# A change to a kernel

A Trainium2 kernel in raw Bass. Each change is traced through the code before it is run; then its result is given, and at the end why.

## The inputs

From the reference program:

~~~python
kernel_name = 'mk_xattn_ffn_d1_seqx_r4_6cc75c'
~~~

The reference program's inputs, by name, type and shape:

~~~text
x: float32 [4, 512, 512]
ctx_2048: float32 [4, 1601, 512]
L0_xattn_q_w: float32 [512, 512]
L0_xattn_q_b: float32 [512]
L0_xattn_k_w: float32 [512, 512]
L0_xattn_k_b: float32 [512]
L0_xattn_v_w: float32 [512, 512]
L0_xattn_v_b: float32 [512]
L0_xattn_k_img_w: float32 [512, 512]
L0_xattn_k_img_b: float32 [512]
L0_xattn_v_img_w: float32 [512, 512]
L0_xattn_v_img_b: float32 [512]
L0_xattn_o_w: float32 [512, 512]
L0_xattn_o_b: float32 [512]
L0_xattn_norm_q_w: float32 [512]
L0_xattn_norm_k_w: float32 [512]
L0_xattn_norm_k_img_w: float32 [512]
L0_ffn_router_w: float32 [32, 512]
L0_ffn_e_bias: float32 [32]
L0_ffn_W_gate: float32 [32, 512, 256]
L0_ffn_W_up: float32 [32, 512, 256]
L0_ffn_W_down: float32 [32, 256, 512]
L0_ffn_shared_gate: float32 [512, 512]
L0_ffn_shared_up: float32 [512, 512]
L0_ffn_shared_down: float32 [512, 512]
~~~

## The kernel

This version passes the check below. Parts that the changes do not touch are left out, as marked.

~~~python
from contextlib import ExitStack
import numpy as np
import concourse.bass as bass
from concourse import mybir
ALU = mybir.AluOpType
ACT = mybir.ActivationFunctionType
F32 = mybir.dt.float32
F16 = mybir.dt.float16
U32 = mybir.dt.uint32
P = 128
BASE = 16512
B, L, D = 4, 512, 512
T = B * L
NC = D // P
HEADS, HD = 16, 32
NG = HEADS // 4
TXT, IMG = 1344, 257
KT = 13
KPAD = KT * P
MIX = TXT // P
SPLIT = TXT - MIX * P
LAST = TXT + IMG - (KT - 1) * P
QT = L // P
WS = 256.0
SHIFT = 16.0
SCALE = 1.0 / float(np.sqrt(HD))
ORDER = [KT - 2, KT - 1, MIX] + list(range(MIX))
SAFE = 1e20
ODD = 1e30
KV_SLOT = [0, 1, 2, 3, 4, 5, 6, 7, 9, 11, 13, 15, 16]
Q_SLOT = [8, 10, 12, 14]
SLOTS = KT + QT
O_SLOT = [6, 7, 10, 11]
KV_AT = {s: k for k, s in enumerate(KV_SLOT)}
Q_AT = {s: j for j, s in enumerate(Q_SLOT)}
STEPS = NG * KT
UNITS = 2 * STEPS
PROBS = 4
ADDS = 9
PRODUCT_SUMS = 2
SEL_BANK = [(4, 5), (1, 3), (6, 7), (4, 5)]
GATE_BANK, FLAG_BANK = 0, 2
HALF = L // 2
NORM_SLOT = [8, 9, 12, 13]
LOW_SLOT = [9, 10, 13, 14]
E, TOPK, CAP, I = 32, 4, 80, 256
GRP, TOPG = 8, 3
NT = T // P
I2 = 512
NI = I2 // P
TROW = D + E
DUMMY = P
BIG = 1000.0
RING = 12
GATHERS = 6
ONEHOTS = 3
RSCALE = 2.5
WQ, WK, WV, WKI, WVI, WO = range(6)
OB, KB, KW, QB, QW = 0, 1, 3, 5, 6
SG, SU, SD = range(3)
class Memory:
    def __init__(self, nc):
        def at(name, offset, shape, dt):
            return nc.alloc_sbuf_tensor_at(name, shape, dt, offset=BASE + offset)
        KB_ = 1024
# ... lines 66 to 111 left out
        self.before = at("before", 206 * KB_ + 512, [P, P], F16)
# ... lines 113 to 130 left out
def attention_program(nc, m, d, x1_dram, x2_dram, table, out, s_turned, s_xr):
    with ExitStack() as ctx:
        def event(name):
            return ctx.enter_context(nc.semaphore(name))
# ... lines 135 to 145 left out
        def halves(at):
            return work[:, at * D:(at + 1) * D].bitcast(F16).rearrange("p (s n) -> p s n", s=2)
# ... lines 148 to 165 left out
        W_ORDER = (WKI, WVI, WK, WV, WQ, WO)
# ... lines 167 to 179 left out
        NUM, DEN = 6, 7
# ... lines 181 to 189 left out
        k_mm, v_mm = event("k_mm"), event("v_mm")
        k_raw, k_sq, k_var, k_rin = event("k_raw"), event("k_sq"), event("k_var"), event("k_rin")
        k_norm, k_hi, k_lo = event("k_norm"), event("k_hi"), event("k_lo")
        k_out, v_out = [event("k_out0"), event("k_out1")], event("v_out")
        d_link, p_link = event("d_link"), event("p_link")
# ... lines 195 to 213 left out
        def upto(eng, sem, n):
            if n > 0:
                eng.wait_ge(sem, n)
        def slot(bb, i):
            return bb * SLOTS + i + 1
        def kvn(bb, k):
            return bb * KT + k + 1
        def xn(bb, j):
            return bb * QT + j + 1
        def keys_turned(eng, bb, i):
            eng.wait_ge(k_out[i % 2], 16 * (bb * ((SLOTS + 1) // 2 if i % 2 == 0 else SLOTS // 2) + i // 2 + 1))
        def rows_turned(eng, sem, bb, j):
            eng.wait_ge(sem[j % 2], 16 * (bb * QT // 2 + j // 2 + 1))
        def gn(bb, g):
            return bb * NG + g + 1
        def step(bb, s):
            return bb * STEPS + s + 1
        def unit(bb, u):
            return bb * UNITS + u + 1
        def added(bb, g, a):
            return (bb * NG + g) * ADDS + a + 1 - PRODUCT_SUMS * (bb // B)
        def weights(p, k):
            return 7 * p + k + 1
        def value_bank(k):
            return NUM if k == KT - 1 else 2 + k % 2
        def rows_of(n):
            return LAST if n == 1 else P
        def loads(bb, k):
            return bb * ((KT + 1) // 2 if k % 2 == 0 else KT // 2) + k // 2 + 1
        def passes(p):
            return [(p * B + b, b) for b in range(B)]
        def out_batch(bb):
            return bb - (1 if bb >= B else 0)
        @block.sync
        def _(sp):
            def load_ctx(bb, b, k):
                sp.dma_start(raw[:, k % 2, :], d["ctx"][b * KT + k]).then_inc(s_raw[k % 2], 16)
            def load_weight(w):
                sp.dma_start(wstage[w], d["w6"][w]).then_inc(s_w[w], 16)
            def load_vec(k, n, s):
                sp.dma_start(vec[:, k, :], d[n].partition_broadcast(P)).then_inc(s, 16)
            def load_x(bb, b):
                sp.dma_start(xraw, d["x"][b * L:(b + 1) * L, :].rearrange("(j p) n -> p j n", p=P)).then_inc(s_x, 16)
            def first_loads(bb, b):
                sp.wait_ge(c_lo, kvn(bb - 1, KT - 2))
                load_ctx(bb, b, 1)
                sp.wait_ge(c_lo, kvn(bb - 1, KT - 1))
                load_ctx(bb, b, 0)
            def residual(q, b, j):
                if j >= 2:
                    sp.wait_ge(n_norm, xn(q, j - 2))
                upto(sp, s_st[j % 2], 16 * ((q * QT + j) // 2))
                sp.dma_start(xres[j % 2], d["x"][b * L + j * P:b * L + (j + 1) * P, :]).then_inc(s_xres[j % 2], 16)
            def store(q, b, j):
                sp.wait_ge(o_out, xn(q, j))
                sp.dma_start(x1_dram[b * L + j * P:b * L + (j + 1) * P, :], xres[j % 2]).then_inc(s_st[j % 2], 16)
            def store_norm(q, b, j):
                sp.wait_ge(n_norm, xn(q, j))
                sp.dma_start(table[b * L + j * P:b * L + (j + 1) * P, 0:D], xn2[j % 2]).then_inc(s_tab[j % 2], 16)
            def turn_key(bb, i):
                sp.wait_ge(k_lo, slot(bb, i))
                if i in Q_AT:
                    j = Q_AT[i]
# ... lines 277 to 282 left out
            def turn_x(bb, j):
                sp.wait_ge(x_lo, xn(bb, j))
                sp.dma_start_transpose(xt[:, j, :].rearrange("p (a k) -> p a k", k=P),
                                       xs[j % 2].rearrange("p s n -> p (s n)")).then_inc(x_out[j % 2], 16)
            def turn_out(q, j):
                sp.wait_ge(n_lo, xn(q, j))
                upto(sp, s_x2[j % 2], 16 * ((q * QT + j) // 2))
                sp.dma_start_transpose(x2st[j % 2].rearrange("p (a k) -> p a k", k=P),
                                       xs2[j % 2].rearrange("p s n -> p (s n)")).then_inc(n_out[j % 2], 16)
            def store_turned(q, b, j):
                rows_turned(sp, n_out, q, j)
                sp.dma_start(x2_dram[b * L + j * P:b * L + (j + 1) * P, :], x2st[j % 2]).then_inc(s_x2[j % 2], 16)
# ... lines 295 to 306 left out
            def one_pass(p):
# ... lines 308 to 319 left out
                for bb, b in passes(p):
# ... lines 321 to 325 left out
                    if b > 0:
                        load_x(bb, b)
                    for i in range(SLOTS):
                        if b == 0 and i == 1:
                            load_x(bb, b)
# ... lines 331 to 367 left out
                    if b + 1 < B:
                        first_loads(bb + 1, b + 1)
                    turn_key(bb, SLOTS - 1)
                bb, b = passes(p)[-1]
                sp.wait_ge(k_mm, slot(bb, SLOTS - 1))
                sp.wait_ge(v_mm, kvn(bb, KT - 1))
                for i in range(3):
# ... lines 375 to 386 left out
            sp.end_ifs()
        @block.gpsimd
        def _(pool):
            pool.memset(ident[:, :], 0.0).then_inc(s_i0, 1)
            pool.wait_ge(s_i0, 1)
            pool.affine_select(out=ident[:, :], in_=ident[:, :], pattern=[[-1, P]], compare_op=ALU.not_equal, fill=1.0,
                               base=0, channel_multiplier=1).then_inc(s_const, 1)
            pool.memset(mhalf, -0.5).then_inc(s_const, 1)
            pool.memset(one, 1.0).then_inc(s_const, 1)
            pool.wait_ge(s_const, 3)
            def key_scale(bb, i):
                pool.wait_ge(k_sq, slot(bb, i))
                pool.tensor_scalar(rtmp, ssq[i % 2], 1.0 / D, 1e-6, ALU.mult, ALU.add).then_inc(k_var, 1)
                pool.wait_ge(k_var, slot(bb, i))
                upto(pool, k_norm, slot(bb, i) - 2)
                pool.tensor_tensor(rin[i % 2], rtmp, mhalf, ALU.pow).then_inc(k_rin, 1)
            pool_steps = [0]
            def own(ins):
                pool_steps[0] += 1
                ins.then_inc(p_link, 1)
                pool.wait_ge(p_link, pool_steps[0])
            def x_scale(bb, j):
                pool.wait_ge(x_mv, xn(bb, j))
                own(pool.tensor_scalar(rs2, mv[:, 1:2], 1.0, 1e-5, ALU.mult, ALU.add))
                pool.tensor_tensor(rs, rs2, mhalf, ALU.pow).then_inc(x_rs, 1)
            def out_scale(q, j):
                pool.wait_ge(n_mv, xn(q, j))
                own(pool.tensor_scalar(rs2n, mvn[j % 2][:, 1:2], 1.0, 1e-5, ALU.mult, ALU.add))
                upto(pool, n_norm, xn(q, j) - 2)
                pool.tensor_tensor(rsn[j % 2], rs2n, mhalf, ALU.pow).then_inc(n_rs, 1)
            def add_bias(q, j):
                if q == 0 and j == 0:
                    pool.wait_ge(s_vo, 64)
                pool.wait_ge(s_xres[j % 2], 16 * (q * QT // 2 + j // 2 + 1))
                pool.tensor_tensor(xres[j % 2], xres[j % 2], vec[:, OB, :], ALU.add).then_inc(o_bias, 1)
            def one_pass(p):
                for bb, b in passes(p):
                    for i in range(SLOTS):
                        if i in (3, 5, 7, 9):
                            x_scale(bb, (i - 3) // 2)
                        key_scale(bb, i)
                        if b > 0 and i in O_SLOT:
                            add_bias(out_batch(bb - 1), O_SLOT.index(i))
                        if b > 0 and i - 1 in O_SLOT:
                            out_scale(out_batch(bb - 1), O_SLOT.index(i - 1))
                bb, b = passes(p)[-1]
                pool.wait_ge(s_xr, 16 * (p + 1))
                pool.wait_ge(a_den, gn(bb, NG - 1))
                for j in range(QT):
                    pool.tensor_tensor(m.x1_last[:, j, :], m.x1_last[:, j, :], vec[:, OB, :], ALU.add).then_inc(l_bias, 1)
            one_pass(0)
            pool.wait_ge(f_flag, 1)
            with pool.If(pool.value_load(flag[0:1, 0:1], min_val=0, max_val=1) > 0):
                one_pass(1)
            pool.end_ifs()
        @block.scalar
        def _(act):
            def first_weight_high(p):
                act.wait_ge(s_w[WKI], 16 * (p + 1))
                for half in range(2):
                    cols = slice(half * 2 * D, (half + 1) * 2 * D)
                    act.activation(wts[:, WKI, 0, cols], wstage[WKI][:, cols], ACT.Copy, scale=WS).then_inc(w_hi, 1)
            def weight_high(p, w):
                act.wait_ge(s_w[w], 16 * (p + 1))
                act.activation(wts[:, w, 0, :], wstage[w], ACT.Copy, scale=WS).then_inc(w_hi, 1)
            def ctx_high(bb, k):
                act.wait_ge(s_raw[k % 2], 16 * loads(bb, k))
                upto(act, v_mm, kvn(bb, k) - 3 if k >= 3 else 0)
                act.copy(hl[k % 3][:, 0, :], raw[:, k % 2, :]).then_inc(c_hi, 1)
            def value_out(bb, k):
                act.wait_ge(v_mm, kvn(bb, k))
                if bb % B == 0 and k == 5:
                    act.wait_ge(w_lo, weights(bb // B, 5))
                if bb == 0 and k == 9:
                    act.wait_ge(w_lo, weights(0, 6))
                act.activation(vals[:, ORDER[k], :], ps[:, value_bank(k), :], ACT.Copy, scale=1.0 / WS).then_inc(v_out, 1)
            def key_high(bb, i):
                act.wait_ge(k_norm, slot(bb, i))
                if i >= 2:
                    keys_turned(act, bb, i - 2)
                act.copy(stack[i % 2][:, 0, :], kraw[i % 2]).then_inc(k_hi, 1)
            def key_square(bb, i):
                act.wait_ge(k_raw, slot(bb, i))
                upto(act, k_var, slot(bb, i) - 2)
                act.activation(junk, kraw[i % 2], ACT.Square, accum_out=ssq[i % 2]).then_inc(k_sq, 1)
            def x_high(bb, j):
                act.wait_ge(x_norm, xn(bb, j))
                if j >= 2:
                    rows_turned(act, x_out, bb, j - 2)
                act.copy(xs[j % 2][:, 0, :], xnorm).then_inc(x_hi, 1)
            def out_high(q, g):
                act.wait_ge(a_at, gn(q, g))
                act.copy(attn[:, g, 0, :], nums[:, g, 0, :]).then_inc(a_hi, 1)
            def norm_high(q, j):
                act.wait_ge(n_norm, xn(q, j))
                if j >= 2:
                    rows_turned(act, n_out, q, j - 2)
                act.copy(xs2[j % 2][:, 0, :], xn2[j % 2]).then_inc(n_hi, 1)
            def project(p, bb, b):
                q = out_batch(bb - 1) if b else None
                if bb > 0:
                    act.wait_ge(a_av, step(bb - 1, STEPS - 2))
                    if b > 0:
                        act.wait_ge(a_sum, added(bb - 1, NG - 1, ADDS - 2))
                        act.wait_ge(a_den, gn(bb - 1, NG - 2))
                    else:
                        act.wait_ge(a_den, gn(bb - 1, NG - 1))
                for i in range(SLOTS):
                    if i + 1 in KV_AT and (b > 0 or i != 1):
                        ctx_high(bb, KV_AT[i + 1])
                    if i >= 2 and i - 2 in KV_AT:
                        value_out(bb, KV_AT[i - 2])
                    if i >= 1:
                        key_high(bb, i - 1)
                    if b > 0 and 2 <= i < 2 + NG:
                        out_high(q, i - 2)
                    if i in (4, 6, 8, 10):
                        x_high(bb, (i - 4) // 2)
                    if b == 0 and i == 0:
                        weight_high(p, WK)
                        ctx_high(bb, 2)
                    key_square(bb, i)
                    if b == 0 and i == 0:
                        weight_high(p, WV)
                    if b == 0 and i == 4:
                        weight_high(p, WQ)
                    if bb == 0 and i == 7:
                        weight_high(p, WO)
                    if b > 0 and i in NORM_SLOT:
                        norm_high(q, NORM_SLOT.index(i))
                value_out(bb, KT - 2)
                key_high(bb, SLOTS - 1)
                if bb >= B:
                    value_out(bb, KT - 1)
            def exponentials(bb, b):
                if b > 0:
                    for j in range(2):
                        for sem in (s_st, s_tab, s_x2):
                            act.wait_ge(sem[j], 16 * ((out_batch(bb - 1) + 1) * QT // 2))
                for s in range(STEPS):
                    n = s % KT
                    g = s // KT
                    rows = rows_of(n)
                    act.wait_ge(a_sc, step(bb, s))
                    if s >= PROBS:
                        a = s - PROBS
                        m = a % KT
                        act.wait_ge(a_av, step(bb, a + 1 if m == 2 else a))
                        if m >= 3:
                            act.wait_ge(a_sum, added(bb, a // KT, max(m - 4, 0)))
                    for half in range(2):
                        u = 2 * s + half
                        pair = (u + 2) % 3
                        act.activation(prob[0:rows, s % PROBS, 2 * half:2 * half + 2, :],
                                       ps[0:rows, 2 * pair:2 * pair + 2, :], ACT.Exp, scale=SCALE).then_inc(a_exp, 1)
                    if bb < B and s == 0:
                        value_out(bb, KT - 1)
            def one_pass(p):
                for bb, b in passes(p):
                    if b == 0:
                        ctx_high(bb, 0)
                        first_weight_high(p)
                        weight_high(p, WVI)
                    project(p, bb, b)
                    if p == 1:
                        act.wait_ge(m_row, bb - B + 1)
                    exponentials(bb, b)
            one_pass(0)
            act.wait_ge(a_rcp, B)
            act.activation(junk, rcp[:, :], ACT.Copy, accum_out=chk[:, 0, B - 1:B]).then_inc(f_chk, 1)
            act.wait_ge(f_flag, 1)
            with act.If(act.value_load(flag[0:1, 0:1], min_val=0, max_val=1) > 0):
                one_pass(1)
            act.end_ifs()
        @block.vector
        def _(dve):
            dve_steps = [0]
            def own(ins):
                dve_steps[0] += 1
                ins.then_inc(d_link, 1)
                return dve_steps[0]
            def first_weight_low(p):
                for half in range(2):
                    cols = slice(half * 2 * D, (half + 1) * 2 * D)
                    dve.wait_ge(w_hi, 7 * p + half + 1)
                    dve.scalar_tensor_tensor(wts[:, WKI, 1, cols], wstage[WKI][:, cols], WS, wts[:, WKI, 0, cols],
                                             ALU.mult, ALU.subtract).then_inc(w_lo, 1)
            def weight_low(p, w):
                dve.wait_ge(w_hi, weights(p, W_ORDER.index(w) + 1))
                dve.scalar_tensor_tensor(wts[:, w, 1, :], wstage[w], WS, wts[:, w, 0, :], ALU.mult,
                                         ALU.subtract).then_inc(w_lo, 1)
            def ctx_low(bb, k):
                dve.wait_ge(c_hi, kvn(bb, k))
                dve.tensor_tensor(hl[k % 3][:, 1, :], raw[:, k % 2, :], hl[k % 3][:, 0, :],
                                  ALU.subtract).then_inc(c_lo, 1)
            def ctx_high(bb, k):
                dve.wait_ge(s_raw[k % 2], 16 * loads(bb, k))
                dve.tensor_copy(hl[k % 3][:, 0, :], raw[:, k % 2, :]).then_inc(c_hi, 1)
            def key_raw(bb, i):
                dve.wait_ge(k_mm, slot(bb, i))
                bank = ps[:, i % 2, :]
                if i in Q_AT:
                    parts = [(0, P, QB)]
                elif KV_AT[i] == 2:
                    parts = [(0, SPLIT, KB), (SPLIT, P, KB + 1)]
                else:
                    parts = [(0, P, KB if KV_AT[i] > 2 else KB + 1)]
                for a, z, bias in parts:
                    ins = dve.scalar_tensor_tensor(kraw[i % 2][a:z, :], bank[a:z, :], 1.0 / WS, vec[a:z, bias, :],
                                                   ALU.mult, ALU.add)
                ins.then_inc(k_raw, 1)
            def key_norm(bb, i):
                dve.wait_ge(k_rin, slot(bb, i))
                if i in Q_AT:
                    parts = [(0, P, QW)]
                elif KV_AT[i] == 2:
                    parts = [(0, SPLIT, KW), (SPLIT, P, KW + 1)]
                else:
                    parts = [(0, P, KW if KV_AT[i] > 2 else KW + 1)]
                for a, z, weight in parts:
                    ins = dve.scalar_tensor_tensor(kraw[i % 2][a:z, :], kraw[i % 2][a:z, :], rin[i % 2][a:z, :],
                                                   vec[a:z, weight, :], ALU.mult, ALU.mult)
                ins.then_inc(k_norm, 1)
            def key_low(bb, i):
                dve.wait_ge(k_hi, slot(bb, i))
                dve.tensor_tensor(stack[i % 2][:, 1, :], kraw[i % 2], stack[i % 2][:, 0, :],
                                  ALU.subtract).then_inc(k_lo, 1)
            def x_stats(bb, j):
                if j == 0:
                    dve.wait_ge(s_x, 16 * (bb + 1))
                dve.wait_ge(d_link, own(dve.bn_stats(st6, xraw[:, j, :])))
                dve.bn_aggr(mv, st6).then_inc(x_mv, 1)
            def x_normed(bb, j):
                dve.wait_ge(x_rs, xn(bb, j))
                dve.tensor_scalar(xnorm, xraw[:, j, :], mv[:, 0:1], rs, ALU.subtract, ALU.mult).then_inc(x_norm, 1)
            def x_low(bb, j):
                dve.wait_ge(x_hi, xn(bb, j))
                dve.tensor_tensor(xs[j % 2][:, 1, :], xnorm, xs[j % 2][:, 0, :], ALU.subtract).then_inc(x_lo, 1)
            def weigh(q, g):
                dve.wait_ge(a_sel, gn(q, g))
                image = own(dve.tensor_tensor(nums[:, g, 1, :], nums[:, g, 1, :], ps[:, NUM, :], ALU.mult))
                dve.tensor_tensor(nums[:, g, 0, :], nums[:, g, 0, :], ps[:, DEN, :], ALU.mult).then_inc(a_mt, 1)
                dve.wait_ge(d_link, image)
                dve.wait_ge(a_mt, gn(q, g))
                dve.scalar_tensor_tensor(nums[:, g, 0, :], nums[:, g, 1, :], vbias[:, g:g + 1], nums[:, g, 0, :],
                                         ALU.add, ALU.add).then_inc(a_at, 1)
            def out_low(q, g):
                dve.wait_ge(a_hi, gn(q, g))
                dve.tensor_tensor(attn[:, g, 1, :], nums[:, g, 0, :], attn[:, g, 0, :], ALU.subtract).then_inc(a_lo, 1)
            def out_rows(q, j):
                dve.wait_ge(o_mm, xn(q, j))
                dve.wait_ge(o_bias, xn(q, j))
                dve.scalar_tensor_tensor(xres[j % 2], ps[:, 6 + j % 2, :], 1.0 / WS, xres[j % 2], ALU.mult,
                                         ALU.add).then_inc(o_out, 1)
            def out_stats(q, j):
                dve.wait_ge(o_out, xn(q, j))
                dve.wait_ge(d_link, own(dve.bn_stats(st6n, xres[j % 2])))
                dve.bn_aggr(mvn[j % 2], st6n).then_inc(n_mv, 1)
            def out_norm(q, j):
                dve.wait_ge(n_rs, xn(q, j))
                upto(dve, s_tab[j % 2], 16 * ((q * QT + j) // 2))
                dve.tensor_scalar(xn2[j % 2], xres[j % 2], mvn[j % 2][:, 0:1], rsn[j % 2], ALU.subtract,
                                  ALU.mult).then_inc(n_norm, 1)
            def norm_low(q, j):
                dve.wait_ge(n_hi, xn(q, j))
                dve.tensor_tensor(xs2[j % 2][:, 1, :], xn2[j % 2], xs2[j % 2][:, 0, :], ALU.subtract).then_inc(n_lo, 1)
            def ffn_weight(p, i):
                dve.wait_ge(s_fw[i], 16 * (p + 1))
                dve.wait_ge(d_link, own(dve.tensor_scalar(swt[i][:, 0, :], sstage[i][:, :], WS, None, ALU.mult)))
                dve.scalar_tensor_tensor(swt[i][:, 1, :], sstage[i][:, :], WS, swt[i][:, 0, :], ALU.mult,
                                         ALU.subtract).then_inc(f_wlo, 1)
            def project(p, bb, b):
                q = out_batch(bb - 1) if b else None
                for i in range(SLOTS):
                    if i + 1 in KV_AT and i != (0 if b > 0 else 1):
                        ctx_low(bb, KV_AT[i + 1])
                    if i >= 1:
                        key_low(bb, i - 1)
                    if b == 0 and i == 0:
                        weight_low(p, WK)
                    if b > 0 and i in NORM_SLOT:
                        out_norm(q, NORM_SLOT.index(i))
                    if b > 0 and i in LOW_SLOT:
                        norm_low(q, LOW_SLOT.index(i))
                    if i in (3, 5, 7, 9):
                        x_stats(bb, (i - 3) // 2)
                    if i in (4, 6, 8, 10):
                        x_normed(bb, (i - 4) // 2)
                    if i in (5, 7, 9, 11):
                        x_low(bb, (i - 5) // 2)
                    if bb == 0:
                        if i == 0:
                            dve.wait_ge(s_vi, 32)
                        if i == 2:
                            dve.wait_ge(s_vt, 32)
                        if i == Q_SLOT[0]:
                            dve.wait_ge(s_vq, 32)
                    if i > 0 or b == 0:
                        key_raw(bb, i)
                    if b == 0 and i == 0:
                        ctx_low(bb, 2)
                        weight_low(p, WV)
                    if b > 0 and 1 <= i < 1 + NG:
                        weigh(q, i - 1)
                    if b > 0 and 2 <= i < 2 + NG:
                        out_low(q, i - 2)
                    if b > 0 and i - 1 in O_SLOT:
                        out_rows(q, O_SLOT.index(i - 1))
                        out_stats(q, O_SLOT.index(i - 1))
                    key_norm(bb, i)
                    if b == 0 and i == 4:
                        weight_low(p, WQ)
                    if bb == 0 and i == 7:
                        weight_low(p, WO)
                    if bb == 0 and i == 12:
                        dve.wait_ge(s_vo, 64)
                        dve.tensor_tensor(vbias, vb2[:, 0, :], vb2[:, 1, :], ALU.add).then_inc(s_const, 1)
                        dve.wait_ge(s_const, 5)
                key_low(bb, SLOTS - 1)
                if 0 < bb < B:
                    check_sums(b - 1)
            def sums_and_results(p, bb, b):
                fl = lambda t: t.rearrange("p h q -> p (h q)")
                for g in range(NG):
                    s0 = g * KT
                    acc = fl(sums[g % 2])
                    if b == B - 1 and g > 0:
                        ffn_weight(p, g - 1)
                    dve.wait_ge(a_img, gn(bb, g))
                    dve.tensor_copy(nums[:, g, 1, :], ps[:, NUM, :]).then_inc(a_ni, 1)
                    for n in range(4, KT):
                        s = s0 + n
                        dve.wait_ge(a_exp, unit(bb, 2 * s + 1))
                        cur = fl(prob[:, s % PROBS, :, :])
                        if n == KT - 1:
                            dve.wait_ge(a_av, step(bb, s))
                            dve.tensor_copy(nums[:, g, 0, :], ps[:, NUM, :]).then_inc(a_nt, 1)
                        if b == B - 1 and g == NG - 1 and n >= KT - PRODUCT_SUMS:
                            continue
                        if n == 4:
                            if g >= 2:
                                dve.wait_ge(a_den, gn(bb, g - 2))
                            elif g == 0:
                                keys_turned(dve, bb, SLOTS - 2)
                                keys_turned(dve, bb, SLOTS - 1)
                            dve.tensor_tensor(acc, fl(prob[:, (s - 1) % PROBS, :, :]), cur, ALU.add).then_inc(a_sum, 1)
                        else:
                            dve.wait_ge(a_sum, added(bb, g, n - 5))
                            dve.tensor_tensor(acc, acc, cur, ALU.add).then_inc(a_sum, 1)
                        if g == NG - 1 and b + 1 < B:
                            if n == 6:
                                ctx_high(bb + 1, 0)
                            if n == 7:
                                ctx_low(bb + 1, 0)
                if b + 1 < B:
                    dve.wait_ge(a_den, gn(bb, NG - 2))
                    key_raw(bb + 1, 0)
                    ctx_low(bb + 1, 1)
                dve.wait_ge(a_den, (bb + 1) * NG)
                dve.reciprocal(rcp[:, :], ps[:, DEN, :]).then_inc(a_rcp, 1)
            def check_sums(b):
                dve.wait_ge(a_rcp, b + 1)
                if b < B - 1:
                    dve.tensor_reduce(chk[:, 0, b:b + 1], rcp[:, :], mybir.AxisListType.X, ALU.add).then_inc(f_chk, 1)
                dve.tensor_reduce(chk[:, 1, b:b + 1], rcp[:, :], mybir.AxisListType.X, ALU.min).then_inc(f_chk, 1)
            def maxima(bb):
                n0 = (bb - B) * HEADS * QT
                for g in range(NG):
                    for h in range(4):
                        for t in range(QT):
                            k = (g * 4 + h) * QT + t
                            bank = 4 * (k % 2)
                            dve.wait_ge(m_sc, n0 + k + 1)
                            flat = ps[:, bank:bank + 4, :].rearrange("p a n -> p (a n)")
                            dve.tensor_reduce(mx[:, g, h, t, 0:1], flat[:, 0:TXT], mybir.AxisListType.X, ALU.max)
                            dve.tensor_reduce(mx[:, g, h, t, 1:2], flat[:, 1536:1536 + IMG], mybir.AxisListType.X,
                                              ALU.max).then_inc(m_max, 1)
                dve.wait_ge(m_max, n0 + HEADS * QT)
                dve.memset(work[:, 16 * D:18 * D], 0.0).then_inc(m_neg, 1)
                dve.wait_ge(m_neg, (bb - B) * (1 + NG) + 1)
                for g in range(NG):
                    dve.tensor_scalar(mh[:, g, :, :, 0:2], mx[:, g, :, :, :].rearrange("p h t s -> p t h s"),
                                      -1.0 / SHIFT, None, ALU.mult).then_inc(m_neg, 1)
                dve.wait_ge(m_turn, bb - B + 1)
                dve.tensor_copy(mxrow[:, :, :].rearrange("p g q -> p (g q)"),
                                ps[:, 0:2, :].rearrange("p a n -> p (a n)").bitcast(F16)).then_inc(m_row, 1)
            def one_pass(p):
                for bb, b in passes(p):
                    if b == 0:
                        ctx_low(bb, 0)
                        first_weight_low(p)
                        weight_low(p, WVI)
                    project(p, bb, b)
                    if p == 1:
                        maxima(bb)
                    sums_and_results(p, bb, b)
            dve.memset(ones[:, :, :, :], 0.0).then_inc(s_z0, 1)
            dve.memset(mxrow[:, :, :], 0.0).then_inc(s_z0, 1)
            dve.wait_ge(s_z0, 2)
            for g in range(NG):
                dve.memset(ones[:, 0, g, 2 * g:HD:8], 1.0)
                dve.memset(ones[:, 1, g, 2 * g + 1:HD:8], 1.0)
                dve.memset(ones[0:SPLIT, 2, g, 2 * g:HD:8], 1.0)
                dve.memset(ones[SPLIT:P, 2, g, 2 * g + 1:HD:8], 1.0)
            dve.wait_ge(s_const, 3)
            for g in range(NG):
                for t in range(2):
                    pick = ident[:, 2 * g + t:P:HD].unsqueeze(2).to_broadcast([P, 4, HD])
                    ins = dve.tensor_copy(sel[:, g, t, :].rearrange("p (h r) -> p h r", h=4), pick)
            ins.then_inc(s_const, 1)
            one_pass(0)
            check_sums(B - 1)
            dve.wait_ge(f_chk, 2 * B)
            dve.tensor_scalar(chk[:, 1, :], chk[:, 1, :], 1.0 / SAFE, ODD, ALU.is_lt, ALU.mult).then_inc(f_chk, 1)
            dve.wait_ge(f_chk, 2 * B + 1)
            dve.tensor_reduce(total, chk[:, :, :].rearrange("p a b -> p (a b)"), mybir.AxisListType.X,
                              ALU.add).then_inc(f_chk, 1)
            dve.wait_ge(f_sum, 1)
            dve.tensor_scalar(flag[:, :], ps[0:1, FLAG_BANK, 0:1], SAFE, 0.0, ALU.is_le, ALU.is_equal).then_inc(f_flag, 1)
            dve.wait_ge(f_flag, 1)
            with dve.If(dve.value_load(flag[0:1, 0:1], min_val=0, max_val=1) > 0):
                one_pass(1)
            dve.end_ifs()
        @block.tensor
        def _(pe):
            PARTS = ((0, 0), (0, 1), (1, 0))
            def product(out, lhs, w, cols=slice(0, P), halfway=None):
                steps = [(c, a, z) for c in range(NC) for a, z in PARTS]
                for k, (c, a, z) in enumerate(steps):
                    if halfway is not None and k == len(steps) // 2:
                        pe.wait_ge(w_lo, halfway)
                    mm = pe.matmul(out, lhs(a, c)[:, cols], wts[:, w, z, c * D:(c + 1) * D],
                                   start=(k == 0), stop=(k == len(steps) - 1))
                return mm
            def mixed(bank, lhs, wt, wi):
                steps = [(c, a, z) for c in range(NC) for a, z in PARTS]
                for k, (c, a, z) in enumerate(steps):
                    for lo, hi, w in ((0, SPLIT, wt), (SPLIT, P, wi)):
                        mm = pe.matmul(ps[lo:hi, bank, :], lhs(a, c)[:, lo:hi], wts[:, w, z, c * D:(c + 1) * D],
                                       start=(k == 0), stop=(k == len(steps) - 1))
                return mm
            def ctx_lhs(k):
                return lambda a, c: hl[k % 3][:, a, c * P:(c + 1) * P]
            def key(bb, i):
                if i == 0:
                    upto(pe, a_exp, bb * UNITS)
                    if bb % B == 0:
                        pe.wait_ge(w_lo, 7 * (bb // B) + 1)
                if i >= 2:
                    pe.wait_ge(k_raw, slot(bb, i - 2))
                bank = i % 2
                if i in Q_AT:
                    j = Q_AT[i]
                    rows_turned(pe, x_out, bb, j)
                    if bb % B == 0 and j == 0:
                        pe.wait_ge(w_lo, weights(bb // B, 5))
                    product(ps[:, bank, :], lambda a, c: xt[:, j, a * D + c * P:a * D + (c + 1) * P], WQ).then_inc(k_mm, 1)
                    return
                k = KV_AT[i]
                pe.wait_ge(c_lo, kvn(bb, k))
                if k == 2:
                    if bb % B == 0:
                        pe.wait_ge(w_lo, weights(bb // B, 3))
                    mixed(bank, ctx_lhs(k), WK, WKI).then_inc(k_mm, 1)
                else:
                    product(ps[:, bank, :], ctx_lhs(k), WK if k > 2 else WKI,
                            halfway=weights(bb // B, 1) if bb % B == 0 and k == 0 else None).then_inc(k_mm, 1)
            def value(bb, k):
                if k >= 2:
                    pe.wait_ge(v_out, kvn(bb, k - 2))
                bank = value_bank(k)
                if k == KT - 1 and bb % B > 0:
                    pe.wait_ge(o_out, xn(out_batch(bb - 1), 2))
                if k == 2:
                    if bb % B == 0:
                        pe.wait_ge(w_lo, weights(bb // B, 4))
                    mixed(bank, ctx_lhs(k), WV, WVI).then_inc(v_mm, 1)
                else:
                    if bb % B == 0 and k == 0:
                        pe.wait_ge(w_lo, weights(bb // B, 2))
                    product(ps[:, bank, :], ctx_lhs(k), WV if k > 2 else WVI).then_inc(v_mm, 1)
            def spread(bb, q, g):
                if g == 0:
                    pe.wait_ge(a_nt, gn(bb, NG - 1))
                    pe.wait_ge(a_rcp, bb + 1)
                else:
                    pe.wait_ge(a_mt, gn(q, g - 1))
                for t, bank in ((1, NUM), (0, DEN)):
                    mm = pe.matmul(ps[:, bank, :], sel[:, g, t, :], rcp[:, :], start=True, stop=True)
                mm.then_inc(a_sel, 1)
            def output(q, j):
                if j == 0:
                    pe.wait_ge(a_lo, gn(q, NG - 1))
                    if q == 0:
                        pe.wait_ge(w_lo, weights(0, 6))
                if j < 2:
                    pe.wait_ge(a_mt, gn(q, NG - 1))
                else:
                    pe.wait_ge(o_out, xn(q, j - 2))
                product(ps[:, 6 + j % 2, :], lambda a, c: attn[:, c, a, j * P:(j + 1) * P], WO).then_inc(o_mm, 1)
            def project(bb, b):
                q = out_batch(bb - 1) if b else None
                for i in range(SLOTS):
                    if i > 0 or b == 0:
                        key(bb, i)
                    if i >= 1 and i - 1 in KV_AT and (i > 1 or b == 0):
                        value(bb, KV_AT[i - 1])
                    if b > 0 and 1 <= i < 1 + NG:
                        spread(bb - 1, q, i - 1)
                    if b > 0 and i in O_SLOT:
                        output(q, O_SLOT.index(i))
            def score_maxima(bb):
                n0 = (bb - B) * HEADS * QT
                keys_turned(pe, bb, SLOTS - 2)
                keys_turned(pe, bb, SLOTS - 1)
                pe.wait_ge(v_out, kvn(bb, KT - 1))
                pe.wait_ge(k_raw, slot(bb, SLOTS - 1))
                if bb % B > 0:
                    pe.wait_ge(o_out, xn(out_batch(bb - 1), QT - 1))
# ... lines 906 to 925 left out
            def attention(bb, b, p):
                def scores(s):
                    g, n = s // KT, s % KT
                    t = ORDER[n]
                    if s == 0:
                        keys_turned(pe, bb, SLOTS - 4)
                        keys_turned(pe, bb, SLOTS - 3)
                        pe.wait_ge(k_raw, slot(bb, SLOTS - 1))
                    else:
                        pe.wait_ge(a_exp, unit(bb, 2 * s - 2))
                    if s == 1:
                        pe.wait_ge(v_out, kvn(bb, KT - 2))
                    if s == KT - 2:
                        keys_turned(pe, bb, SLOTS - 2)
                    if s == KT - 1:
                        keys_turned(pe, bb, SLOTS - 1)
                    terms = [(keys[:, ka, g, t * P:(t + 1) * P], quer[:, qa, g, :]) for ka, qa in PARTS]
                    if p == 1:
# ... lines 944 to 950 left out
                def numerator(s, h, a, z, first, last):
                    g, n = s // KT, s % KT
                    return pe.matmul(ps[h * HD:(h + 1) * HD, NUM, :],
                                     vals[a:z, ORDER[n], g * P + h * HD:g * P + (h + 1) * HD],
                                     prob[a:z, s % PROBS, h, :], start=first, stop=last)
                def numerators(s, rows, first, last):
                    for h in range(4):
                        mm = numerator(s, h, 0, rows, first, last)
                    return mm
                def image_part(s, rows, a, z, first=False):
                    for h in range(4):
                        mm = pe.matmul(ps[h * HD:(h + 1) * HD, DEN, a:z], ones[0:rows, 1, s // KT, :],
                                       prob[0:rows, s % PROBS, h, a:z], start=first, stop=False)
                    return mm
                def mixed_image(s):
                    g = s // KT
                    for h in range(4):
                        pe.matmul(ps[h * HD:(h + 1) * HD, DEN, :], ones[0:SPLIT, 2, g, :],
                                  prob[0:SPLIT, s % PROBS, h, :], start=False, stop=False)
                        mm = numerator(s, h, SPLIT, P, False, True)
                    return mm
# ... lines 972 to 980 left out
                def text_part(g, a, z, last=False):
                    for h in range(4):
                        mm = pe.matmul(ps[h * HD:(h + 1) * HD, DEN, a:z], ones[:, 0, g, :], sums[g % 2][:, h, a:z],
                                       start=False, stop=last)
                    return mm
# ... lines 986 to 1044 left out
            def one_pass(p):
                for bb, b in passes(p):
                    project(bb, b)
                    if p == 1:
                        value(bb, KT - 1)
                        score_maxima(bb)
                    attention(bb, b, p)
# ... lines 1052 to 1060 left out
_ORDER_OF_W = ("q_w", "k_w", "v_w", "k_img_w", "v_img_w", "o_w")
# ... lines 1062 to 1079 left out
def ffn_program(nc, m, d, x1_dram, table, out, s_turned):
    with ExitStack() as ctx:
        def event(name):
            return ctx.enter_context(nc.semaphore("f_" + name))
# ... lines 1084 to 1087 left out
        identf, before, ones16, io32, ebias, ia, ib, idx = (
            m.identf, m.before, m.ones16, m.io32, m.ebias, m.ia, m.ib, m.idx)
# ... lines 1090 to 1100 left out
        LB = (B - 1) * QT
# ... lines 1102 to 1123 left out
        def upto(eng, sem, n):
            if n > 0:
                eng.wait_ge(sem, n)
        ROUTER, POSITION = 6, 7
        OUT_BANK = [4, 5, 7, 4]
        TURN_BANK = [5, 7, 4, 5]
        def slot_row(k):
            return (32 * k, 6) if k < 4 else (0, 7)
        N_CONST = 10
        @block.sync
        def _(sp):
            def load_expert(n):
                sp.dma_start(wring[n % RING][:, :], d["wx"][n]).then_inc(s_ring[n % RING], 16)
# ... lines 1137 to 1145 left out
            def load_rows(k):
                upto(sp, s_o, 16 * QT * k)
                sp.dma_start(x1b[:, :, :], x1_dram[k * L:(k + 1) * L, :].rearrange("(j p) n -> p j n", p=P)).then_inc(
                    s_xl, 16)
            def results(k):
                for q in range(QT):
                    j = k * QT + q
                    sp.wait_ge(f_ac, j + 1)
                    sp.dma_start(out[j * P:(j + 1) * P, :], (x1b if k < B - 1 else x1t)[:, q, :]).then_inc(s_o, 16)
# ... lines 1155 to 1205 left out
            def gather(n):
                pool.indirect_dma_start(out=xg[n % GATHERS][:, :], out_offset=None, in_=table[:, :],
                                        in_offset=bass.IndirectOffsetOnAxis(ap=idx[:, n:n + 1], axis=0)).then_inc(
                    s_g[n % GATHERS], 16)
            def scatter(n):
                pool.wait_ge(m_yf, n + 1)
                pool.indirect_dma_start(out=out[:, :], out_offset=bass.IndirectOffsetOnAxis(ap=idx[:, n:n + 1], axis=0),
                                        in_=yf[n % 2][:, :], in_offset=None, compute_op=ALU.add).then_inc(s_sc, 16)
# ... lines 1214 to 1223 left out
            def out_high(g):
                act.wait_ge(t_at, g + 1)
                act.copy(attn[:, g, 0, :], nums[:, g, 0, :]).then_inc(t_hi, 1)
            def gate_tanh(n):
                act.wait_ge(f_gu, n + 1)
                upto(act, f_t, n)
                act.activation(ex[:, :], ps[:, n % 2, :], ACT.Tanh, scale=0.5 / WS).then_inc(f_e, 1)
            def gate_high(n):
                act.wait_ge(f_h, n + 1)
                if n % NI == 0:
                    upto(act, f_dn, n)
                act.copy(hs[:, 0, n % NI, :], rc[:, :]).then_inc(f_hi, 1)
            def norm_high(j):
                act.wait_ge(n_norm, j + 1)
                act.copy(xs[j][:, 0, :], xn[j]).then_inc(n_hi, 1)
            def norm_store(j):
                act.wait_ge(n_turn, j + 1)
                act.copy(x2t[B - 1][:, j, :, :, :].rearrange("p a c k -> p (a c k)"),
                         ps[:, TURN_BANK[j], :].bitcast(F16)).then_inc(n_out, 1)
# ... lines 1243 to 1269 left out
            def expert_tanh(n):
                act.wait_ge(m_gu, n + 1)
                upto(act, m_h, n)
                act.activation(eg[:, :], ps[0:CAP, 7 if n % 2 == 0 else 0, 0:I], ACT.Tanh, scale=0.5).then_inc(m_e, 1)
            def hidden_copy(n):
                act.wait_ge(m_ht, n + 1)
                upto(act, m_y, n - 1)
                act.copy(ht[n % 2][:, :, :].rearrange("p c s -> p (c s)"), ps[:, 1, 0:2 * CAP]).then_inc(m_hc, 1)
            def weighted(n):
                act.wait_ge(m_y, n + 1)
                upto(act, s_sc, 16 * (n - 1))
                act.activation(yf[n % 2][:, :], ps[0:CAP, 2 + n % 2, :], ACT.Copy,
                               scale=xg[n % GATHERS][:, D + n:D + n + 1]).then_inc(m_yf, 1)
# ... lines 1283 to 1289 left out
        def _(dve):
            count = [0]
            def chain(ins):
                count[0] += 1
                ins.then_inc(link, 1)
                dve.wait_ge(link, count[0])
            TT = dve.tensor_tensor
# ... lines 1297 to 1306 left out
            def out_low(g):
                dve.wait_ge(t_hi, g + 1)
                TT(attn[:, g, 1, :], nums[:, g, 0, :], attn[:, g, 0, :], ALU.subtract).then_inc(t_lo, 1)
            def out_rows(j):
                dve.wait_ge(t_mm, j + 1)
                dve.scalar_tensor_tensor(x1t[:, j, :], ps[:, OUT_BANK[j], :], 1.0 / WS, x1t[:, j, :], ALU.mult,
                                         ALU.add).then_inc(t_out, 1)
                dve.wait_ge(t_out, j + 1)
                chain(dve.bn_stats(st6, x1t[:, j, :]))
                dve.bn_aggr(mv[j], st6).then_inc(n_mv, 1)
            def out_norm(j):
                dve.wait_ge(n_rs, j + 1)
                dve.tensor_scalar(xn[j], x1t[:, j, :], mv[j][:, 0:1], rs[j], ALU.subtract, ALU.mult).then_inc(n_norm, 1)
            def norm_low(j):
                dve.wait_ge(n_hi, j + 1)
                TT(xs[j][:, 1, :], xn[j], xs[j][:, 0, :], ALU.subtract).then_inc(n_lo, 1)
            def gate(n):
                dve.wait_ge(f_e, n + 1)
                upto(dve, f_lo, n)
                dve.scalar_tensor_tensor(rc[:, :], ex[:, :], 1.0, ps[:, n % 2, :], ALU.add, ALU.mult).then_inc(f_t, 1)
                dve.wait_ge(f_t, n + 1)
                dve.scalar_tensor_tensor(rc[:, :], rc[:, :], 0.5 / WS / WS, ps[:, 2 + n % 2, :], ALU.mult,
                                         ALU.mult).then_inc(f_h, 1)
            def gate_low(n):
                dve.wait_ge(f_hi, n + 1)
                TT(hs[:, 1, n % NI, :], rc[:, :], hs[:, 0, n % NI, :], ALU.subtract).then_inc(f_lo, 1)
            def residual(bk, *tiles):
                if bk < B - 1 and tiles[0] == 0:
                    dve.wait_ge(s_xl, 16 * (bk + 1))
                for q in tiles:
                    dve.wait_ge(f_dn, bk * 4 + q + 1)
                    xq = (x1b if bk < B - 1 else x1t)[:, q, :]
                    dve.scalar_tensor_tensor(xq, ps[:, 4 + q % 2, :], 1.0 / WS, xq, ALU.mult, ALU.add).then_inc(f_ac, 1)
# ... lines 1340 to 1342 left out
            G = [fl(t) for t in gt]
            def top(values):
                for j in range(NT):
                    ins = dve.max(top8[:, j, :], values[:, j, :])
                chain(ins)
            def top_index(values):
                for j in range(NT):
                    ins = dve.max_index(gidx[:, j, :], top8[:, j, :], values[:, j, :])
                chain(ins)
            def is_rank(dst, r, iota, n):
                chain(TT(dst[:, :, :], gt[5][:, :, r:r + 1].to_broadcast([P, NT, n]),
                         iota[:, :].unsqueeze(1).to_broadcast([P, NT, n]), ALU.is_equal))
            def also(dst, src):
                chain(TT(dst[:, :, :], dst[:, :, :], src[:, :, :], ALU.add))
            def counted(a, z):
                for j in range(a, z):
                    chain(TT(c16[:, j, :], c16[:, j - 1, :], m16[:, j - 1, :], ALU.add))
            def one_hot(j):
                if j >= ONEHOTS:
                    dve.wait_ge(e_a2, j - ONEHOTS + 1)
                TT(oneh[:, j % ONEHOTS, :, :], ioS[:, :, :], pv16[:, j, :].unsqueeze(1).to_broadcast([P, CAP, E]),
                   ALU.is_equal).then_inc(e_oh, 1)
# ... lines 1365 to 1498 left out
            def rows_copy(n):
                dve.wait_ge(m_xt, n + 1)
                upto(dve, m_gu, n - 1)
                dve.tensor_copy(xgt[n % 2][:, :, :].rearrange("p c s -> p (c s)"), ps[:, 6, 0:NC * CAP]).then_inc(m_xc, 1)
            def hidden(n):
                gu = ps[0:CAP, 7 if n % 2 == 0 else 0, :]
                dve.wait_ge(m_e, n + 1)
                upto(dve, m_ht, n)
                chain(dve.scalar_tensor_tensor(hh[:, :], eg[:, :], 1.0, gu[:, 0:I], ALU.add, ALU.mult))
                dve.scalar_tensor_tensor(hh[:, :], hh[:, :], 0.5, gu[:, I:2 * I], ALU.mult, ALU.mult).then_inc(m_h, 1)
# ... lines 1509 to 1519 left out
        def _(pe):
            PARTS = ((0, 0), (0, 1), (1, 0))
            def product(out_, lhs, rhs, chunks):
                steps = [(c, a, z) for c in range(chunks) for a, z in PARTS]
                for k, (c, a, z) in enumerate(steps):
                    mm = pe.matmul(out_, lhs(a, c), rhs(z, c), start=(k == 0), stop=(k == len(steps) - 1))
                return mm
            def spread(g):
                image, text = SEL_BANK[g]
                if g == 3:
                    pe.wait_ge(t_mt, 1)
                pe.matmul(ps[:, image, :], sel[:, g, 1, :], rcp[:, :], start=True, stop=True)
                pe.matmul(ps[:, text, :], sel[:, g, 0, :], rcp[:, :], start=True, stop=True).then_inc(t_sel, 1)
            def output(j):
                if j == 0:
                    pe.wait_ge(t_lo, NG)
                if j == 3:
                    pe.wait_ge(t_out, 1)
                product(ps[:, OUT_BANK[j], :], lambda a, c: attn[:, c, a, j * P:(j + 1) * P],
                        lambda z, c: wts[:, WO, z, c * D:(c + 1) * D], NC).then_inc(t_mm, 1)
# ... lines 1540 to 1551 left out
            def route(j):
                if j >= LB:
                    pe.wait_ge(n_out, j - LB + 1)
                return product(ps[:, ROUTER, j * E:(j + 1) * E], lambda a, c: x2t[j // QT][:, j % QT, a, c, :],
                               lambda z, c: rwt[:, z, c * E:(c + 1) * E], NC)
            def gate_up(n):
                bk, it = n // NI, n % NI
                upto(pe, f_h, n - 1)
                for w, bank in ((SG, n % 2), (SU, 2 + n % 2))[1 if n == 0 else 0:]:
                    mm = product(ps[:, bank, :], lambda a, c: swt[w][:, a, c * D + it * P:c * D + (it + 1) * P],
                                 lambda z, c: x2t[bk][:, :, z, c, :], NC)
                mm.then_inc(f_gu, 1)
            def down_part(bk, q, chunks):
                for c in chunks:
                    for a, z in PARTS:
                        mm = pe.matmul(ps[:, 4 + q % 2, :], hs[:, a, c, q * P:(q + 1) * P],
                                       swt[SD][:, z, c * D:(c + 1) * D], start=(c == 0 and (a, z) == PARTS[0]),
                                       stop=(c == NI - 1 and (a, z) == PARTS[-1]))
                return mm
# ... lines 1571 to 1580 left out
            def down_next(bk, q):
                pe.wait_ge(f_ac, bk * 4 + q - 1)
                down_part(bk, q, range(NI)).then_inc(f_dn, 1)
# ... lines 1584 to 1646 left out
            def turn_rows(n):
                pe.wait_ge(s_g[n % GATHERS], 16 * (n // GATHERS + 1))
                upto(pe, m_xc, n)
                for c in range(NC):
                    tr = pe.transpose(ps[:, 6, c * CAP:(c + 1) * CAP], xg[n % GATHERS][:, c * P:(c + 1) * P],
                                      identf[0:CAP, 0:CAP])
                tr.then_inc(m_xt, 1)
# ... lines 1654 to 1661 left out
            def turn_hidden(n):
                pe.wait_ge(m_h, n + 1)
                upto(pe, m_hc, n)
                for c in range(2):
                    tr = pe.transpose(ps[:, 1, c * CAP:(c + 1) * CAP], hh[:, c * P:(c + 1) * P], identf[0:CAP, 0:CAP])
                tr.then_inc(m_ht, 1)
            def down_rows(n):
                pe.wait_ge(m_hc, n + 1)
                upto(pe, m_yf, n - 1)
                for c in range(2):
                    mm = pe.matmul(ps[0:CAP, 2 + n % 2, :], ht[n % 2][:, c, :],
                                   wring[n % RING][:, (NC + c) * D:(NC + c + 1) * D], start=(c == 0), stop=(c == 1))
                mm.then_inc(m_y, 1)
# ... lines 1675 to 1690 left out
    def chunks(w):
        k, n = w.shape
        return w.reshape(k // P, P, n).transpose(1, 0, 2).reshape(P, -1)
# ... lines 1694 to 1697 left out
def build(nc, d, out):
    x1_dram = nc.dram_tensor("x1", (T, D), F32).ap()
    x2_dram = nc.dram_tensor("x2t_rows", (T, 2 * D), F16).ap()
    table = nc.dram_tensor("table", (T + DUMMY, TROW), F32).ap()
    m = Memory(nc)
    with ExitStack() as ctx:
        m.ps = ctx.enter_context(nc.psum_tensor("ps", [P, 8, 512], F32))
        s_turned = [ctx.enter_context(nc.semaphore(n)) for n in ("s_turned0", "s_turned1")]
        s_xr = ctx.enter_context(nc.semaphore("s_xr"))
        attention_program(nc, m, d, x1_dram, x2_dram, table, out, s_turned, s_xr)
        ffn_program(nc, m, d, x1_dram, table, out, s_turned)
def kernel(**inputs):
# ... lines 1710 to 1714 left out
    d = {n[3:]: nc.dram_tensor(n, a.shape, mybir.dt.from_np(a.dtype), kind="ExternalInput").ap()
         for n, a in arrays.items()}
    out = nc.dram_tensor("out", (T + DUMMY, D), F32, kind="ExternalOutput").ap()
# ... lines 1718 to 1721 left out
~~~

## The check

Each version is built for the chip and then run in the instruction-level simulator with its race detector on. The run must end, and the outputs must be finite and agree with the reference within bounds. A version can fail by a data race, a semaphore race, a deadlock, NaN or inf, wrong values, a read of memory that it has not written, or a refusal by the build. The simulator fills memory that was never written with NaN and refuses most reads of bytes that still belong to an earlier tile.

## Change 1, to the kernel above

~~~diff
--- before.py
+++ after.py
@@ -661,7 +661,7 @@
                     if i + 1 in KV_AT and i != (0 if b > 0 else 1):
                         ctx_low(bb, KV_AT[i + 1])
                     if i >= 1:
-                        key_low(bb, i - 1)
+                        key_norm(bb, i - 1)
                     if b == 0 and i == 0:
                         weight_low(p, WK)
                     if b > 0 and i in NORM_SLOT:
@@ -683,6 +683,8 @@
                             dve.wait_ge(s_vq, 32)
                     if i > 0 or b == 0:
                         key_raw(bb, i)
+                    if i >= 1:
+                        key_low(bb, i - 1)
                     if b == 0 and i == 0:
                         ctx_low(bb, 2)
                         weight_low(p, WV)
@@ -693,7 +695,6 @@
                     if b > 0 and i - 1 in O_SLOT:
                         out_rows(q, O_SLOT.index(i - 1))
                         out_stats(q, O_SLOT.index(i - 1))
-                    key_norm(bb, i)
                     if b == 0 and i == 4:
                         weight_low(p, WQ)
                     if bb == 0 and i == 7:
@@ -702,6 +703,7 @@
                         dve.wait_ge(s_vo, 64)
                         dve.tensor_tensor(vbias, vb2[:, 0, :], vb2[:, 1, :], ALU.add).then_inc(s_const, 1)
                         dve.wait_ge(s_const, 5)
+                key_norm(bb, SLOTS - 1)
                 key_low(bb, SLOTS - 1)
                 if 0 < bb < B:
                     check_sums(b - 1)
~~~

### Trace

1. Hunks in order, all on the DVE queue inside attention `project`.
 - Hunk 1: the top of iteration i calls `key_norm(bb, i - 1)` in place of `key_low(bb, i - 1)`. It touches `kraw`, `rin`, `vec`, `k_rin`, `k_norm`.
 - Hunk 2: `key_low(bb, i - 1)` follows `key_raw(bb, i)`. It touches `stack`, `kraw`, `k_hi`, `k_lo`.
 - Hunk 3: `key_norm(bb, i)` leaves the iteration's end.
 - Hunk 4: `key_norm(bb, SLOTS - 1)` goes before the final `key_low`.

2. Are all calls made once, in order? SLOTS = 17. Iteration 1 normalises 0, iteration 2 normalises 1, iteration 9 normalises 8, iteration 16 normalises 15, and the tail normalises 16. `key_low` covers the same range, so per batch `k_norm` and `k_lo` each gain 17 and `slot` values stay correct. Slot 2 keeps its 64/64 split because `i in Q_AT` and `KV_AT[i]` use the passed index.

3. First trip, b = 0. DVE runs `ctx_low(1)`, WK, `key_raw(0)`, `ctx_low(2)`, WV. ACT has done `ctx_high(2)` before `key_square(0)`. Iteration 1 takes `key_norm(0)`, waiting `k_rin` 1; Pool gets there from `k_sq` 1, which needs only `k_raw` 1. ACT's `key_high(0)` then sees `k_norm` 1. DVE needs `k_mm` 2 for `key_raw(1)`; PE `key(1)` needs `c_lo` for context 1, already issued. `key_low(0)` finally waits `k_hi` 1. No circle.

4. Middle trip, i = 9, b > 0. `ctx_low` for slot 10 does not exist, since 10 is a query. `key_norm(8)` waits Pool's `key_scale(8)`, issued ahead of `out_scale(1)`. `out_norm(1)` then has its `n_rs`. `norm_low(0)` needs ACT `norm_high(0)`, after `key_square(8)`, whose `k_raw` came in iteration 8. `x_stats(3)` precedes Pool's `key_scale(9)`, needed only in iteration 10. This order closes.

5. Does Pool block on results DVE now gives later? `key_scale(i)` waits for slot i-2's `k_norm`. For i = 9 that is `key_norm(7)`, issued in iteration 8. At i = 7, `out_scale(0)` waits `n_mv`, but `k_rin` for slot 7 is already out. At i = 12, `key_norm(11)` needs `key_scale(11)`, ahead of `add_bias(3)` and `out_scale(2)`.

6. Attention leftovers: in iteration 2, ACT needs `key_norm(1)` before `out_high(0)`; DVE gives it at the top, and `weigh(0)` ran in iteration 1. `out_low(0)` therefore advances.

7. Can SP be held by later `k_lo`? `turn_key(i-1)` now depends on `out_norm`, `x_low` and `key_raw(i)` too. PE query slots 8, 10, 12, 14 use x tiles lowered in iterations 5, 7, 9, 11, three earlier. The exact SP interleaving, including `residual(3)` and `turn_out`, is left out and is not guessed at.

8. Cross-engine reuse of `kraw[i % 2]`: `key_raw(i)` overwrites slot i-2. ACT's square finished before `k_rin`; ACT's copy finished before `key_low(i-2)` passed `k_hi`, in iteration i-1. For slot 9, slot 7 is released in iteration 8. `rin` is guarded by `k_norm`, `ssq` by `k_var`, and `stack` by `keys_turned(act, bb, i - 2)` before `k_hi`.

9. Same-engine reuse: formerly `key_low(i-2)` preceded `key_raw(i-1)`, whose increment came back through `k_rin`. Now `key_low(i-2)` follows `key_raw(i-1)`, so that chain no longer proves its completion before `key_raw(i)`. The hazard is a read followed by a write of `kraw[i % 2]` on DVE. "VectorE: DVE Perf Modes" in the Trainium skill describes emptying the pipeline before the next op, and its measured staleness is a read after a write. With `key_norm(i-1)` between in the strict FIFO, the older read streams out before the overwrite. A detector demanding a semaphore here remains a residual risk.

10. RAW within the moved code: `key_norm(i-1)` reads `key_raw(i-1)` through `k_rin`. `key_low(i-1)` reads the normalised tile after `k_hi`, for which ACT waited on `k_norm`. At a batch edge, `key_raw(bb+1, 0)` follows the previous tail `key_low(16)` and its `k_hi` wait; `key_norm(0)` then runs in iteration 1.

11. Bias and weight vectors are awaited no later than before: slot 0's norm follows `s_vi`, slot 2's follows `s_vt`, slot 8's follows `s_vq`. The `bn_stats` scratch keeps its `d_link` and `o_out` waits. Arithmetic is unchanged.

12. The riskiest access is `key_raw(i)` overwriting what `key_low(i-2)` read; DVE order and the earlier `dve.wait_ge(k_hi, slot(bb, i))` close it. The unseen SP order leaves some deadlock doubt. The forecast is a pass.

Verdict before the run: it passes the check (chance of passing: 72 in 100).

### Result

The version failed with a data race.

~~~text
RaceCondition: Single-core race (core 0)
WRITE(work_55) without proper synchronization with prior op READ(work_55) which is DVE instruction #38, but this WRITE is only synchronized with DVE instructions through #37.
Prior Instruction I-5611 : DVE TensorTensor wait:S[k_hi]>=1 out=[dt.float16@work_55_set+18944:[[20480, 128], [1, 512]]] in=[dt.float32@work_55_set+8192:[[10240, 128], [1, 512]], dt.float16@work_55_set+18432:[[20480, 128], [1, 512]]] op=AluOpType.subtract  update:S[k_lo]++1
Current Instruction I-5618 : DVE TensorScalarPtr wait:S[k_mm]>=3 out=[dt.float32@work_55_set+8192:[[10240, 64], [1, 512]]] in=[dt.float32@ps_set:[[4096, 64], [1, 512]], 0.00390625, dt.float32@vec_58_set+512:[[3584, 64], [1, 512]]] op0=AluOpType.mult reverse0=False op1=AluOpType.add reverse1=False apply_transpose=False is_tensor_scalar_addr=False is_scalar_tensor_tensor=True is_tensor_tensor_scan=False negate_second_output=False 
~~~

## Trying a fix

Step 9 names this hazard and wrongly closes it by queue order. The prior read, `k_hi` >= 1, is `key_low(0)`; the write, `k_mm` >= 3, is `key_raw(2)` on partitions 0-63. `key_raw(i)` must wait for `k_lo` of slot i-2; batch edges already wait in `keys_turned`.

~~~diff
--- before.py
+++ after.py
@@ -585,4 +585,6 @@
             def key_raw(bb, i):
                 dve.wait_ge(k_mm, slot(bb, i))
+                if i >= 2:
+                    dve.wait_ge(k_lo, slot(bb, i - 2))
                 bank = ps[:, i % 2, :]
                 if i in Q_AT:
~~~

`key_low(i-2)` is issued one iteration before `key_raw(i)`, so the wait on its own `k_lo` increment adds no circle and proves the read complete. The counts stay the same. Reuse of `xnorm` is covered by the `k_rin` wait in `key_norm`, and reuse of `st6n` by `n_rs`. The remaining risk is the left-out SP order, where a later `k_lo` could hold back a transpose or load that DVE or PE needs. Chance of passing: 84 in 100.

The patched version passed the check.

The run confirms that waiting for slot i-2's `k_lo` clears the race and that the left-out SP order brings no deadlock; the patched version was not run on a chip. It cures the fault and keeps the whole reorder. The printed code shows no second place to mend. That `keys_turned` covers the batch edges is only likely: the lines that raise `k_out` for the keys are left out. The edges do not rest on it alone: DVE's printed waits on `a_sum` count its own increments made after `key_low(bb, SLOTS - 1)`, and they stand before `key_raw(bb + 1, 0)`.

## Why change 1 failed

The rule comes from the message: a DVE write must be synchronised with a prior DVE read even though both are on the same engine. A wait in front of the read only lets it start; the increment that `key_low(i - 2)` itself makes, or that of a later DVE compute instruction, shows its end.

In the passing kernel `key_low(0)` stood before `key_raw(1)`, so the `k_rin` wait for slot 1 covered both.

On a chip harm is unlikely (not run): the skill gives VectorE's queue as a strict FIFO, and its page on VectorE measures only stale reads after a write, which one intervening DVE op removed. Here `key_norm(1)` intervenes. For write after read it reports no measurement, so page and checker differ in strictness.

The trace in hindsight. Step 9 found the exact pair, then closed it with "the older read streams out before the overwrite". That is an argument about the chip, while the check runs a race detector. The step named a detector that demands a semaphore as a residual risk, yet the forecast let FIFO order stand as the answer.

Step 12 is false: `dve.wait_ge(k_hi, slot(bb, i - 2))` precedes the read and shows nothing about its end. Step 8's "slot 7 is released in iteration 8" holds for ACT's accesses; DVE's own read by `key_low(7)` is merely issued there. The doubt of steps 7 and 12 about the SP order did not come true: the patched version ran to its end.

The code showed the stricter convention: `dve.wait_ge(a_sum, added(bb, g, n - 5))` and `dve.wait_ge(d_link, image)` wait on DVE's own increments. Those are reads after writes, yet they show that queue order is not taken as completion. With no such wait on `k_lo`, counting for slots 0 to 2 gives the failure in the first batch.

To carry over. When a DVE read is moved past the instruction whose completion a later wait proves, check that some wait still covers that read before DVE overwrites the buffer; the wait that let the read start does not, and this detector does not accept queue order.
